# Order of weight prefetch, probability shuffle and adjacency loads on the sync queue, in a fused eight-head graph attention with layer norm

A Trainium2 kernel in raw Bass, reviewed for correctness before it was run.

## The reference

~~~python
import numpy as np
import jax
import jax.numpy as jnp
def _softmax(x, axis=-1):
    return jax.nn.softmax(x, axis=axis)
def _gelu(x):
    return jax.nn.gelu(x, approximate=True)
def _silu(x):
    return jax.nn.silu(x)
def _sigmoid(x):
    return jax.nn.sigmoid(x)
def _layernorm(x, axis=-1, eps=1e-05):
    m = jnp.mean(x, axis=axis, keepdims=True)
    v = jnp.var(x, axis=axis, keepdims=True)
    return (x - m) / jnp.sqrt(v + eps)
def _scatter_add(tgt, idx, src, axis=0):
    return tgt.at[idx].add(src)
def _segment_sum(src, seg, n):
    return jax.ops.segment_sum(src, seg, n)
kernel_name = 'mk_adj_resnorm_d1_adj_r2_cd0312'
def setup_inputs(seed: int=0):
    np.random.seed(seed)
    _w = jnp.asarray
    def _rec_inputs():
        import jax
        import jax.numpy as jnp
        _gk = jax.random.key(seed)
        x = -0.000929 + 1 * jax.random.normal(jax.random.fold_in(_gk, 1), (2048, 256), jnp.float32)
        _a = jax.random.bernoulli(jax.random.fold_in(_gk, 2), 0.00390625, (2048, 2048))
        _af = _a.astype(jnp.float32)
        _af = _af * jax.random.uniform(jax.random.fold_in(_gk, 3), (2048, 2048), jnp.float32, 0.05, 5.22011)
        adj = _af
        return (x, adj)
    x, adj = _rec_inputs()
    def _L0_gnn_setup():
        import jax, jax.numpy as jnp
        import numpy as np
        N = 1024
        HID = 256
        H = 8
        key = jax.random.key(seed)
        ks = jax.random.split(key, 8)
        x = jax.random.normal(ks[0], (N, HID), dtype=jnp.float32)
        sp = jax.random.normal(ks[1], (N, N), dtype=jnp.float32)
        zero_mask = jax.random.uniform(ks[2], (N, N)) < 0.2
        spatial_encoding = jnp.where(zero_mask, 0.0, sp)
        edge_encoding = jax.random.normal(ks[3], (N, N), dtype=jnp.float32)
        s = 1.0 / np.sqrt(HID)
        Wq = jax.random.normal(ks[4], (HID, HID * H), dtype=jnp.float32) * s
        Wk = jax.random.normal(ks[5], (HID, HID * H), dtype=jnp.float32) * s
        Wv = jax.random.normal(ks[6], (HID, HID * H), dtype=jnp.float32) * s
        Wout = jax.random.normal(ks[7], (HID * H, HID), dtype=jnp.float32) * (1.0 / np.sqrt(HID * H))
        return {'x': x, 'spatial_encoding': spatial_encoding, 'edge_encoding': edge_encoding, 'Wq': Wq, 'Wk': Wk, 'Wv': Wv, 'Wout': Wout}
    _L0_gnn_all = _L0_gnn_setup()
    _L0_gnn_in = {k: v for k, v in _L0_gnn_all.items() if k in ('Wq', 'Wk', 'Wv', 'Wout')}
    del _L0_gnn_all
    return {'x': x, 'adj': adj, 'L0_gnn_Wq': _L0_gnn_in['Wq'], 'L0_gnn_Wk': _L0_gnn_in['Wk'], 'L0_gnn_Wv': _L0_gnn_in['Wv'], 'L0_gnn_Wout': _L0_gnn_in['Wout']}
def reference(x, adj, L0_gnn_Wq, L0_gnn_Wk, L0_gnn_Wv, L0_gnn_Wout):
    import jax
    import jax.numpy as jnp
    def _L0_gnn_ref(x, spatial_encoding, edge_encoding, Wq, Wk, Wv, Wout):
        import jax, jax.numpy as jnp
        import numpy as np
        N = 1024
        HID = 256
        H = 8
        n, d = x.shape
        h = Wq.shape[1] // d
        scale = d ** (-0.5)
        q = (x @ Wq).reshape(h, n, d)
        k = (x @ Wk).reshape(h, n, d)
        v = (x @ Wv).reshape(h, n, d)
        a = jnp.einsum('hnd,hmd->hnm', q, k) * scale
        a = a + spatial_encoding + edge_encoding
        mask = spatial_encoding == 0.0
        a = jnp.where(mask, -1000000.0, a)
        a = jax.nn.softmax(a, axis=-1)
        a = jnp.where(mask, 0.0, a)
        out = jnp.einsum('hnm,hmd->hnd', a, v)
        out = out.transpose(1, 0, 2).reshape(n, h * d)
        return out @ Wout
    x = _layernorm(x + _L0_gnn_ref(x, adj, adj, L0_gnn_Wq, L0_gnn_Wk, L0_gnn_Wv, L0_gnn_Wout), axis=-1)
    return x
_drawn_inputs = setup_inputs
def setup_inputs(seed=0):
    import zlib
    import numpy as np
    out = dict(_drawn_inputs(seed))
    spreads = {}
    factors = {}
    for name, (base, spread) in spreads.items():
        noise = np.random.default_rng([zlib.crc32(name.encode()), seed]).standard_normal(out[name].shape)
        drawn = base * np.exp(spread * noise) if base else spread * noise
        out[name] = jnp.asarray(drawn.astype(out[name].dtype))
    for name, factor in factors.items():
        out[name] = (out[name] * factor).astype(out[name].dtype)
    return out
~~~

## The kernel before

This version deadlocked:

~~~text
DeadlockException: Deadlock detected!
simulate(): machine quiescent with 26 timeline(s) still parked — deadlock:
  core 0 I-15168: parked on SemWait { wait: SyncWait { sync_type: semaphore, id: 108, ant_name: Some("w_hi"), wait_mode: sem_ge_imm, wait_value: Some(22), wait_reg: None }, receive_overhead_ns: 35 }
  core 0 I-15170: parked on DeviceAcquire { device: Engine { engine: Pool, component: WAIT_STAGE }, role: OTHER, parts: DeviceParts { mask: 65535, mode: 0 } }
  core 0 I-15172: parked on DeviceAcquire { device: Engine { engine: Pool, component: WAIT_STAGE }, role: OTHER, parts: DeviceParts { mask: 65535, mode: 0 } }
  core 0 I-15174: parked on DeviceAcquire { device: Engine { engine: Pool, component: WAIT_STAGE }, role: OTHER, parts: DeviceParts { mask: 65535, mode: 0 } }
  core 0 I-15176: parked on DeviceAcquire { device: Engine { engine: Pool, component: WAIT_STAGE }, role: OTHER, parts: DeviceParts { mask: 65535, mode: 0 } }
  core 0 I-15178: parked on DeviceAcquire { device: Engine { engine: Pool, component: WAIT_STAGE }, role: OTHER, parts: DeviceParts { mask: 65535, mode: 0 } }
  core 0 I-15180: parked on DeviceAcquire { device: Engine { engine: Pool, component: WAIT_STAGE }, role: OTHER, parts: DeviceParts { mask: 65535, mode: 0 } }
  core 0 I-15182: parked on DeviceAcquire { device: Engine { engine: Pool, component: WAIT_STAGE }, role: OTHER, parts: DeviceParts { mask: 65535, mode: 0 } }
[cut]
~~~

~~~python
from contextlib import ExitStack
import concourse.bass as bass
from concourse import mybir
F32 = mybir.dt.float32
F32R = mybir.dt.float32r
U8 = mybir.dt.uint8
ALU = mybir.AluOpType
ACT = mybir.ActivationFunctionType
AX_X = mybir.AxisListType.X
P = 128
BANK = 512
HI, LO = 0, 1
BIG = 2.0 ** 100
FLOOR = -1.0e6
NO_FLOOR = -(2.0 ** 120)
LOWEST = -3.0e38
EPS = 1e-5
QUAD, QUADS = 32, 4
LAG = 3
RING = 6
SLOTS = 5
def graph_attention_layernorm(nc, x, adj, wq, wk, wv, wout, out):
    N, D = x.shape
    H = wq.shape[1] // D
    C = N // (N // H)
    R = N // H
    KC = D // P
    HALVES = R // P
    TILES = C * HALVES
    BANKS = N // BANK
    TPB = BANK // P
    CHUNKS = N // P
    ALL = H * TILES
    SCALE = float(D) ** -0.5
    assert C == H and KC == 2 and HALVES == 2 and BANKS == 4 and BANK == KC * R and TILES == 16
    with ExitStack() as ctx:
        def sem(name):
            return ctx.enter_context(nc.semaphore(name))
        def sbuf(name, shape, dt=F32, where=ctx):
            return where.enter_context(nc.sbuf_tensor(name, shape, dt))
        m_dram = nc.dram_tensor("m_dram", [TILES, P, N], F32, kind="Internal").ap()
        y_acc = sbuf("y_acc", [P, TILES, D])
        ident = sbuf("ident", [P, P])
        k_split = sbuf("k_split", [P, 2, KC, N], F32R)
        v_split = sbuf("v_split", [P, CHUNKS, 2, D], F32R)
        q_split = [sbuf(f"q_split{i}", [P, 2, KC, R], F32R) for i in range(2)]
        vt_split = [sbuf(f"vt_split{i}", [P, 2, KC, R], F32R) for i in range(2)]
        before = ExitStack()
        raw_places = []
        for i in range(SLOTS + 1):
            sbuf(f"high_place{i}", [P, KC, D], where=before)
            raw_places.append(sbuf(f"raw_w{i}", [P, KC, D], where=before))
        sbuf("high_place_x", [P, HALVES, D], where=before)
        raw_x = sbuf("raw_x", [P, HALVES, D], where=before)
        raw_slot, raw_wout = raw_places[:SLOTS], raw_places[SLOTS]
        before.close()
        w_slot = [sbuf(f"w_slot{i}", [P, 2, KC, D], F32R) for i in range(SLOTS)]
        w_out = sbuf("w_out", [P, 2, KC, D], F32R)
        x_t = sbuf("x_t", [P, 2, KC, R], F32R)
        m_sb = [sbuf(f"m_sb{i}", [P, N]) for i in range(2)]
        t_p = sbuf("t_p", [P, N])
        blocks = [sbuf(f"blocks{i}", [P, N]) for i in range(2)]
        p_turned = sbuf("p_turned", [P, N])
        p_split = [sbuf(f"p_split{i}", [P, 2, N], F32R) for i in range(2)]
        Y_LATE = TILES - 4
        adj_chunk = [y_acc[:, Y_LATE + 2 * i:Y_LATE + 2 * i + 2, :].rearrange("p a d -> p (a d)") for i in range(2)]
        zero_mark = sbuf("zero_mark", [P, BANK], U8)
        small = sbuf("small", [P, 180])
        taken = [0]
        def part_of_small(n):
            taken[0] += n
            return small[:, taken[0] - n:taken[0]]
        maxima = part_of_small(TILES * (BANKS + 1)).rearrange("p (t b) -> p t b", t=TILES)
        neg_max, row_sum, floor_exp, rdenom, count, no_mask = (part_of_small(TILES) for _ in range(6))
        chunk_count = part_of_small(BANKS)
        ln = m_sb[0]
        bn = ln[:, 0:6]
        mean_var = ln[:, 8:8 + 2 * TILES].rearrange("p (t s) -> p t s", s=2)
        var_eps, std, rstd, newton, inv = (ln[:, 64 + i * TILES:64 + (i + 1) * TILES] for i in range(5))
        y_bank = [ctx.enter_context(nc.psum_tensor(f"y_bank{i}", [P, BANK], F32)) for i in range(2)]
        bank = [ctx.enter_context(nc.psum_tensor(f"bank{i}", [P, BANK], F32)) for i in range(RING)]
        ident_filled, ident_ready = sem("ident_filled"), sem("ident_ready")
        x_loaded = sem("x_loaded")
        w_loaded = [sem(f"w_loaded{i}") for i in range(SLOTS)]
        w_hi, w_lo = sem("w_hi"), sem("w_lo")
        wout_loaded, wout_hi, wout_lo = sem("wout_loaded"), sem("wout_hi"), sem("wout_lo")
        y_init, y_late = sem("y_init"), sem("y_late")
        projected, proj_hi = sem("projected"), sem("proj_hi")
        scores_done = sem("scores_done")
        emptied = [sem(f"emptied{i}") for i in range(RING)]
        max_ready, exp_done, floor_done = sem("max_ready"), sem("exp_done"), sem("floor_done")
        turned = sem("turned")
        shuffled = [sem(f"shuffled{i}") for i in range(QUADS)]
        p_hi, p_lo = sem("p_hi"), sem("p_lo")
        denom_ready, rdenom_ready = sem("denom_ready"), sem("rdenom_ready")
        y_done, y_half, y_added = sem("y_done"), sem("y_half"), sem("y_added")
        adj_loaded = [sem(f"adj_loaded{i}") for i in range(2)]
        marked, m_chunk, counted, floor_part, floors = (sem("marked"), sem("m_chunk"), sem("counted"),
                                                        sem("floor_part"), sem("floors"))
        m_stored = sem("m_stored")
        m_loaded = [sem(f"m_loaded{i}") for i in range(2)]
        bn_ready, mv_ready, ln_var, ln_std = sem("bn_ready"), sem("mv_ready"), sem("ln_var"), sem("ln_std")
        ln_step, normed, stored = sem("ln_step"), sem("normed"), sem("stored")
        adj_rows = adj.rearrange("(f p c) j -> c f p j", f=HALVES, c=C)
        x_tokens = x.rearrange("(f p c) e -> f p c e", f=HALVES, c=C)
        out_tokens = out.rearrange("(f p c) e -> f p c e", f=HALVES, c=C)
        y_tokens = y_acc[:].rearrange("p (c f) e -> p f c e", f=HALVES)
        TERMS = [(a, b, k) for k in range(KC) for a, b in ((HI, HI), (HI, LO), (LO, HI))]
        home, nth, fills = {}, {}, [0] * RING
        def give_home(key):
            r = len(home) % RING
            fills[r] += 1
            home[key] = (r, fills[r])
            if key[0] != "s":
                nth[key] = len(nth)
        w_order = {}
        def in_order(key):
            give_home(key)
            if key[0] in ("k", "q", "vt"):
                w_order[key] = len(w_order)
        VALUES_FROM = LAG
        LAST_Q = 2 * (C - 2)
        TURN_X = LAST_Q + 1
        in_order(("x", 0))
        for tau in range(ALL):
            h, t = divmod(tau, TILES)
            if t == 0:
                for c in range(C):
                    in_order(("k", h, c))
                in_order(("q", h, 0))
            if t == VALUES_FROM:
                for c in range(C + 1):
                    if c < C:
                        in_order(("vt", h, c))
                    if c:
                        in_order(("v", h, c - 1))
            for b in range(BANKS):
                in_order(("s", tau, b))
                if b == 1 and t % 2 == 0 and t <= LAST_Q:
                    in_order(("q", h, t // 2 + 1))
                if b == 1 and t == TURN_X and h + 1 < H:
                    in_order(("x", h + 1))
        w_keys = list(w_order)
        def q_slot(h, c):
            return q_split[(h * C + c) % 2]
        def halves(bank_ap):
            return bank_ap[:].rearrange("p (o r) -> p o r", o=2)
        def place_of(key, part):
            kind, h = key[0], key[1]
            if kind == "x":
                return x_t[:, part]
            if kind == "k":
                return k_split[:, part, :, key[2] * R:(key[2] + 1) * R]
            if kind == "q":
                return q_slot(h, key[2])[:, part]
            if kind == "vt":
                return vt_split[key[2] % 2][:, part]
            return v_split[:, key[2] * HALVES:(key[2] + 1) * HALVES, part, :]
        def w_of(key):
            return w_slot[w_order[key] % SLOTS]
        def rows_of(w, h):
            return w[h * R:(h + 1) * R, :].rearrange("(a p) e -> p a e", p=P)
        def quad(i):
            return slice(i * QUAD, (i + 1) * QUAD)
        def by_chunk(ap):
            return ap.rearrange("p (j i b) -> p j i b", i=QUADS, b=QUAD)
        with nc.Block() as block:
            @block.sync
            def _(sp):
                src = {"k": wk, "q": wq, "vt": wv}
                def load_x(h):
                    if h:
                        sp.wait_ge(projected, nth["q", h - 1, C - 1] + 1)
                    sp.dma_start(raw_x[:], rows_of(x, h)).then_inc(x_loaded, 16)
                loaded = [0]
                def load_w(upto):
                    while loaded[0] < min(upto, len(w_keys)):
                        n = loaded[0]
                        loaded[0] = n + 1
                        key = w_keys[n]
                        if n >= SLOTS:
                            sp.wait_ge(projected, nth[w_keys[n - SLOTS]] + 1)
                        columns = src[key[0]].rearrange("(k p) n -> p k n", p=P)[:, :, key[2] * D:(key[2] + 1) * D]
                        sp.dma_start(raw_slot[n % SLOTS][:], columns).then_inc(w_loaded[n % SLOTS], 16)
                def load_w_behind(*key):
                    load_w(w_order[key] + SLOTS + 1)
                def load_wout(h):
                    if h:
                        sp.wait_ge(projected, nth["v", h - 1, C - 1] + 1)
                    sp.dma_start(raw_wout[:], rows_of(wout, h)).then_inc(wout_loaded, 16)
                def load_adj(a):
                    if a >= TILES * BANKS:
                        return
                    t, q = divmod(a, BANKS)
                    if a >= 2:
                        sp.wait_ge(m_chunk, a - 1)
                    sp.dma_start(adj_chunk[a % 2], adj_rows[t // 2, t % 2][:, q * BANK:(q + 1) * BANK]
                                 ).then_inc(adj_loaded[a % 2], 16)
                def store_m(t):
                    sp.wait_ge(m_chunk, (t + 1) * BANKS)
                    if t:
                        sp.wait_ge(m_stored, 16 * t)
                    sp.dma_start(m_dram[t], m_sb[t % 2][:]).then_inc(m_stored, 16)
                def shuffle(tau, i):
                    if i == 0:
                        sp.wait_ge(turned, tau + 1)
                    if tau:
                        sp.wait_ge(p_lo, 4 * (tau - 1) + i + 1)
                    for j in range(QUADS):
                        sp.dma_start(p_turned[quad(j), i * BANK:(i + 1) * BANK],
                                     blocks[tau % 2][quad(i), j * BANK:(j + 1) * BANK]).then_inc(shuffled[i], 16)
                load_x(0)
                load_w(2)
                load_adj(0)
                load_w(3)
                load_adj(1)
                load_w(SLOTS)
                for a in range(2, BANKS):
                    load_w_behind("k", 0, a - 2)
                    load_adj(a)
                for c in range(2, 6):
                    load_w_behind("k", 0, c)
                load_wout(0)
                for tau in range(ALL + 1):
                    h, t = divmod(tau, TILES)
                    if h == 0:
                        store_m(t)
                        if t == 1:
                            for f in range(HALVES):
                                sp.dma_start(y_tokens[:, f, :Y_LATE // 2], x_tokens[f][:, :Y_LATE // 2]
                                             ).then_inc(y_init, 16)
                        if t == TILES - 1:
                            for f in range(HALVES):
                                sp.dma_start(y_tokens[:, f, Y_LATE // 2:], x_tokens[f][:, Y_LATE // 2:]
                                             ).then_inc(y_late, 16)
                    opens, sums = tau < ALL and t == 0, t == VALUES_FROM
                    if opens:
                        if h:
                            load_wout(h)
                        load_w_behind("k", h, 2)
                    if sums:
                        load_w_behind("vt", h, 1)
                    for i in range(QUADS):
                        if tau:
                            shuffle(tau - 1, i)
                        if h == 0 and t + 1 < TILES:
                            load_adj((t + 1) * BANKS + i)
                        if opens:
                            load_w_behind("k", h, 3 + i)
                        if sums:
                            load_w_behind("vt", h, 2 + i)
                    if opens:
                        load_w_behind("q", h, 0)
                    if sums:
                        load_w_behind("vt", h, C - 1)
                    if tau < ALL and t % 2 == 0 and t <= LAST_Q:
                        load_w_behind("q", h, t // 2 + 1)
                    if t == LAST_Q and h + 1 < H:
                        load_x(h + 1)
                assert loaded[0] == len(w_keys)
                def store_out(first, stop):
                    for f in range(HALVES):
                        sp.dma_start(out_tokens[f][:, first:stop], y_tokens[:, f, first:stop]).then_inc(stored, 16)
                sp.wait_ge(normed, 8)
                store_out(0, 4)
                sp.wait_ge(normed, TILES - 2)
                store_out(4, C - 1)
                for f in range(HALVES):
                    sp.wait_ge(normed, TILES - 1 + f)
                    sp.dma_start(out_tokens[f][:, C - 1], y_tokens[:, f, C - 1]).then_inc(stored, 16)
                sp.wait_ge(stored, 16 * 3 * HALVES)
            @block.tensor
            def _(pe):
                def own(key):
                    r, fill = home[key]
                    if fill > 1:
                        pe.wait_ge(emptied[r], fill - 1)
                    return bank[r]
                def wait_emptied(key):
                    r, fill = home[key]
                    pe.wait_ge(emptied[r], fill)
                def project(key, left, right):
                    dst = own(key)
                    for o in range(2):
                        for i, (a, b, k) in enumerate(TERMS):
                            mm = nc.tensor.matmul(dst[:, o * R:(o + 1) * R], left[:, a, k, o * P:(o + 1) * P],
                                                  right[:, b, k, :], start=(i == 0), stop=(i == len(TERMS) - 1))
                    mm.then_inc(projected, 1)
                def project_x(key):
                    pe.wait_ge(w_lo, w_order[key] + 1)
                    project(key, w_of(key), x_t)
                def turn_x(h):
                    dst = own(("x", h))
                    pe.wait_ge(x_loaded, 16 * (h + 1))
                    for kc in range(KC):
                        for f in range(HALVES):
                            mm = nc.tensor.transpose(dst[:, kc * R + f * P:kc * R + (f + 1) * P],
                                                     raw_x[:, f, kc * P:(kc + 1) * P], ident[:])
                    mm.then_inc(projected, 1)
                def scores(tau, b):
                    h, t = divmod(tau, TILES)
                    f = t % 2
                    dst = own(("s", tau, b))
                    q = q_slot(h, t // 2)
                    if b == 0 and f == 0:
                        wait_emptied(("q", h, t // 2))
                    if t == 0:
                        wait_emptied(("k", h, 2 * b))
                        wait_emptied(("k", h, 2 * b + 1))
                    for i, (a, kk, k) in enumerate(TERMS):
                        mm = nc.tensor.matmul(dst[:], q[:, a, k, f * P:(f + 1) * P],
                                              k_split[:, kk, k, b * BANK:(b + 1) * BANK],
                                              start=(i == 0), stop=(i == len(TERMS) - 1))
                    mm.then_inc(scores_done, 1)
                def values(tau, g):
                    h, t = divmod(tau, TILES)
                    y = y_bank[tau % 2]
                    if g == 0:
                        pe.wait_ge(p_lo, 4 * (tau + 1))
                        if tau >= 2:
                            pe.wait_ge(y_added, tau - 1)
                    if t == 0:
                        wait_emptied(("v", h, 2 * g))
                        wait_emptied(("v", h, 2 * g + 1))
                    for j in range(TPB * g, TPB * (g + 1)):
                        hi, lo = (p_split[tau % 2][:, part, j * P:(j + 1) * P] for part in (HI, LO))
                        first, last = j == 0, j == CHUNKS - 1
                        if first:
                            nc.tensor.matmul(y[:], hi, v_split[:, j].rearrange("p s d -> p (s d)"),
                                             start=True, stop=False)
                        nc.tensor.matmul(y[:, 0:D], lo, v_split[:, j, HI], start=False, stop=False)
                        if not first:
                            mm = nc.tensor.matmul(y[:], hi, v_split[:, j].rearrange("p s d -> p (s d)"),
                                                  start=False, stop=last)
                    if g == BANKS - 1:
                        mm.then_inc(y_done, 1)
                pe.wait_ge(ident_ready, 1)
                turn_x(0)
                wait_emptied(("x", 0))
                for tau in range(ALL + LAG):
                    h, t = divmod(tau, TILES)
                    if tau < ALL and t == 0:
                        if h:
                            wait_emptied(("x", h))
                        for c in range(C):
                            project_x(("k", h, c))
                        project_x(("q", h, 0))
                    if tau < ALL and t == VALUES_FROM:
                        pe.wait_ge(wout_lo, h + 1)
                        for c in range(C + 1):
                            if c < C:
                                project_x(("vt", h, c))
                            if c:
                                wait_emptied(("vt", h, c - 1))
                                project(("v", h, c - 1), vt_split[(c - 1) % 2], w_out)
                    for g in range(BANKS):
                        if tau < ALL:
                            scores(tau, g)
                            if g == 1 and t % 2 == 0 and t <= LAST_Q:
                                project_x(("q", h, t // 2 + 1))
                            if g == 1 and t == TURN_X and h + 1 < H:
                                turn_x(h + 1)
                        if tau >= LAG:
                            values(tau - LAG, g)
            @block.gpsimd
            def _(pool):
                nc.gpsimd.memset(t_p[:, 0:P], 1.0).then_inc(ident_filled, 1)
                pool.wait_ge(ident_filled, 1)
                nc.gpsimd.affine_select(out=ident[:], in_=t_p[:, 0:P], compare_op=ALU.is_equal, fill=0.0, base=0,
                                        pattern=[[-1, P]], channel_multiplier=1).then_inc(ident_ready, 1)
                split = [0]
                def lo_w(upto):
                    while split[0] < min(upto, len(w_keys)):
                        n = split[0]
                        split[0] = n + 1
                        w = w_slot[n % SLOTS]
                        pool.wait_ge(w_hi, n + 1)
                        nc.gpsimd.tensor_tensor(w[:, LO], raw_slot[n % SLOTS][:], w[:, HI].bitcast(F32),
                                                ALU.subtract).then_inc(w_lo, 1)
                def lo_wout(h):
                    pool.wait_ge(wout_hi, h + 1)
                    nc.gpsimd.tensor_tensor(w_out[:, LO], raw_wout[:], w_out[:, HI].bitcast(F32),
                                            ALU.subtract).then_inc(wout_lo, 1)
                def lo_p(tau, i):
                    hi, lo = (by_chunk(p_split[tau % 2][:, part])[:, :, i, :] for part in (HI, LO))
                    pool.wait_ge(p_hi, 4 * tau + i + 1)
                    nc.gpsimd.tensor_tensor(lo, p_turned[:, i * BANK:(i + 1) * BANK].rearrange(
                        "p (j b) -> p j b", b=QUAD), hi.bitcast(F32), ALU.subtract).then_inc(p_lo, 1)
                lo_w(3)
                for tau in range(ALL + LAG):
                    h, t = divmod(tau, TILES)
                    if tau < ALL and t == 0:
                        for c in range(C):
                            lo_w(w_order["k", h, c] + 4)
                            if c % 2 == 1 and tau:
                                lo_p(tau - 2, c // 2)
                        lo_w(w_order["q", h, 0] + 4)
                        lo_wout(h)
                    if tau < ALL and t == VALUES_FROM:
                        for c in range(C):
                            lo_w(w_order["vt", h, c] + 4)
                            if c % 2 == 1:
                                lo_p(tau - 2, c // 2)
                    for i in range(QUADS):
                        if 2 <= tau < ALL + 2 and not (tau < ALL and t in (0, VALUES_FROM)):
                            lo_p(tau - 2, i)
                    if tau < ALL and t % 2 == 0 and t <= LAST_Q:
                        lo_w(w_order["q", h, t // 2 + 1] + 5)
            @block.scalar
            def _(act):
                split = [0]
                def hi_w(upto):
                    while split[0] < min(upto, len(w_keys)):
                        n = split[0]
                        split[0] = n + 1
                        w = w_slot[n % SLOTS]
                        act.wait_ge(w_loaded[n % SLOTS], 16 * (n // SLOTS + 1))
                        nc.scalar.activation(w[:, HI], raw_slot[n % SLOTS][:], ACT.Copy).then_inc(w_hi, 1)
                def hi_wout(h):
                    act.wait_ge(wout_loaded, 16 * (h + 1))
                    nc.scalar.activation(w_out[:, HI], raw_wout[:], ACT.Copy).then_inc(wout_hi, 1)
                def hi_of(key):
                    act.wait_ge(projected, nth[key] + 1)
                    nc.scalar.activation(place_of(key, HI), halves(bank[home[key][0]]), ACT.Copy,
                                         scale=SCALE / 2 if key[0] == "q" else 1.0).then_inc(proj_hi, 1)
                def exp_tile(tau):
                    t = tau % TILES
                    act.wait_ge(max_ready, tau + 1)
                    nc.scalar.activation(t_p[:], t_p[:], ACT.Exp, bias=neg_max[:, t:t + 1], scale=1.0,
                                         accum_out=row_sum[:, t:t + 1]).then_inc(exp_done, 1)
                    nc.scalar.activation(floor_exp[:, t:t + 1], maxima[:, t, BANKS:BANKS + 1], ACT.Exp,
                                         bias=neg_max[:, t:t + 1], scale=1.0).then_inc(floor_done, 1)
                def hi_p(tau, i):
                    if i == 0 and tau >= 2:
                        act.wait_ge(y_done, tau - 1)
                    act.wait_ge(shuffled[i], 64 * (tau + 1))
                    nc.scalar.activation(by_chunk(p_split[tau % 2][:, HI])[:, :, i, :],
                                         p_turned[:, i * BANK:(i + 1) * BANK].rearrange("p (j b) -> p j b", b=QUAD),
                                         ACT.Copy).then_inc(p_hi, 1)
                def sqrt_of(part, tiles):
                    act.wait_ge(ln_var, part + 1)
                    nc.scalar.activation(std[:, tiles], var_eps[:, tiles], ACT.Sqrt).then_inc(ln_std, 1)
                def load_m(tau):
                    if tau == TILES:
                        act.wait_ge(m_stored, 16 * TILES)
                    act.dma_start(m_sb[tau % 2][:], m_dram[tau % TILES]).then_inc(m_loaded[tau % 2], 16)
                hi_of(("x", 0))
                hi_w(3)
                for tau in range(ALL + LAG):
                    h, t = divmod(tau, TILES)
                    if 1 <= tau <= ALL:
                        exp_tile(tau - 1)
                    if TILES <= tau + 1 < ALL:
                        load_m(tau + 1)
                    if tau < ALL and t == 0:
                        for c in range(C):
                            hi_of(("k", h, c))
                            hi_w(w_order["k", h, c] + 4)
                            if c % 2 == 1 and tau:
                                hi_p(tau - 2, c // 2)
                        hi_of(("q", h, 0))
                        hi_w(w_order["q", h, 0] + 4)
                        hi_wout(h)
                    if tau < ALL and t == VALUES_FROM:
                        for c in range(C + 1):
                            if c < C:
                                hi_of(("vt", h, c))
                                hi_w(w_order["vt", h, c] + 4)
                            if c:
                                hi_of(("v", h, c - 1))
                            if c % 2 == 1:
                                hi_p(tau - 2, c // 2)
                    for i in range(QUADS):
                        if 2 <= tau < ALL + 2 and not (tau < ALL and t in (0, VALUES_FROM)):
                            hi_p(tau - 2, i)
                    if tau < ALL and t % 2 == 0 and t <= LAST_Q:
                        hi_of(("q", h, t // 2 + 1))
                        hi_w(w_order["q", h, t // 2 + 1] + 5)
                    if t == TURN_X and h + 1 < H:
                        hi_of(("x", h + 1))
                sqrt_of(0, slice(0, TILES - 1))
                sqrt_of(1, slice(TILES - 1, TILES))
            @block.vector
            def _(dve):
                def lo_of(key):
                    r = home[key][0]
                    dve.wait_ge(proj_hi, nth[key] + 1)
                    hi = place_of(key, HI).bitcast(F32)
                    if key[0] == "q":
                        nc.vector.scalar_tensor_tensor(out=place_of(key, LO), in0=halves(bank[r]), scalar=SCALE / 2,
                                                       in1=hi, op0=ALU.mult, op1=ALU.subtract
                                                       ).then_inc(emptied[r], 1)
                    else:
                        nc.vector.tensor_tensor(place_of(key, LO), halves(bank[r]), hi, ALU.subtract
                                                ).then_inc(emptied[r], 1)
                def score(tau, b):
                    r, t = home["s", tau, b][0], tau % TILES
                    dve.wait_ge(scores_done, BANKS * tau + b + 1)
                    if b == 0 and tau >= TILES:
                        dve.wait_ge(m_loaded[tau % 2], 16 * (tau // 2 - TILES // 2 + 1))
                    if b == 0 and tau:
                        dve.wait_ge(turned, tau)
                    if tau < TILES:
                        dve.wait_ge(m_chunk, (tau + 1) * BANKS)
                    nc.vector.tensor_tensor_reduce(out=t_p[:, b * BANK:(b + 1) * BANK], in0=bank[r][:],
                                                   in1=m_sb[tau % 2][:, b * BANK:(b + 1) * BANK], scale=2.0,
                                                   scalar=LOWEST, op0=ALU.add, op1=ALU.max,
                                                   accum_out=maxima[:, t, b:b + 1]).then_inc(emptied[r], 1)
                def row_max(tau):
                    t = tau % TILES
                    for b in range(BANKS):
                        r, fill = home["s", tau, b]
                        dve.wait_ge(emptied[r], fill)
                    if tau < TILES:
                        dve.wait_ge(floors, tau + 1)
                    nc.vector.tensor_reduce(neg_max[:, t:t + 1], maxima[:, t], AX_X, ALU.max,
                                            negate=True).then_inc(max_ready, 1)
                def turn(tau):
                    if tau >= 2:
                        for i in range(QUADS):
                            dve.wait_ge(shuffled[i], 64 * (tau - 1))
                    dve.wait_ge(exp_done, tau + 1)
                    nc.vector.transpose(blocks[tau % 2][:].rearrange("p (q j b) -> p j q b", q=QUADS, b=QUAD),
                                        t_p[:].rearrange("p (j q b) -> p j q b", q=QUADS, b=QUAD)
                                        ).then_inc(turned, 1)
                def denominator(tau):
                    t = tau % TILES
                    dve.wait_ge(floor_done, tau + 1)
                    nc.vector.scalar_tensor_tensor(out=row_sum[:, t:t + 1], in0=floor_exp[:, t:t + 1],
                                                   scalar=count[:, t:t + 1], in1=row_sum[:, t:t + 1],
                                                   op0=ALU.mult, op1=ALU.add).then_inc(denom_ready, 1)
                    dve.wait_ge(denom_ready, tau + 1)
                    nc.vector.reciprocal(rdenom[:, t:t + 1], row_sum[:, t:t + 1]).then_inc(rdenom_ready, 1)
                def add_y(tau):
                    t = tau % TILES
                    y = y_acc[:, t, :]
                    if tau == 0:
                        dve.wait_ge(y_init, 32)
                    if tau == Y_LATE:
                        dve.wait_ge(y_late, 32)
                    dve.wait_ge(rdenom_ready, tau + 1)
                    dve.wait_ge(y_done, tau + 1)
                    nc.vector.scalar_tensor_tensor(out=y, in0=y_bank[tau % 2][:, 0:D], scalar=rdenom[:, t:t + 1], in1=y,
                                                   op0=ALU.mult, op1=ALU.add).then_inc(y_half, 1)
                    dve.wait_ge(y_half, tau + 1)
                    nc.vector.scalar_tensor_tensor(out=y, in0=y_bank[tau % 2][:, D:2 * D], scalar=rdenom[:, t:t + 1],
                                                   in1=y, op0=ALU.mult, op1=ALU.add).then_inc(y_added, 1)
                def build(t, q):
                    a = t * BANKS + q
                    rows = BANK // C
                    dve.wait_ge(adj_loaded[a % 2], 16 * (a // 2 + 1))
                    if a:
                        dve.wait_ge(m_chunk, a)
                    nc.vector.tensor_scalar(zero_mark[:], adj_chunk[a % 2], 0.0, None, ALU.is_equal, ALU.add,
                                            accum_out=chunk_count[:, q:q + 1]).then_inc(marked, 1)
                    if q == 0 and t >= 2:
                        dve.wait_ge(m_stored, 16 * (t - 1))
                    dve.wait_ge(marked, a + 1)
                    nc.vector.scalar_tensor_tensor(
                        out=m_sb[t % 2][:].rearrange("p (c r) -> p c r", c=C)[:, :, q * rows:(q + 1) * rows],
                        in0=zero_mark[:].rearrange("p (r c) -> p c r", c=C), scalar=-BIG,
                        in1=adj_chunk[a % 2].rearrange("p (r c) -> p c r", c=C),
                        op0=ALU.mult, op1=ALU.add).then_inc(m_chunk, 1)
                    if q == BANKS - 1:
                        nc.vector.tensor_reduce(count[:, t:t + 1], chunk_count, AX_X, ALU.add).then_inc(counted, 1)
                        dve.wait_ge(counted, t + 1)
                        nc.vector.tensor_scalar(no_mask[:, t:t + 1], count[:, t:t + 1], 0.0, NO_FLOOR,
                                                ALU.is_equal, ALU.mult).then_inc(floor_part, 1)
                        dve.wait_ge(floor_part, t + 1)
                        nc.vector.tensor_scalar(maxima[:, t, BANKS:BANKS + 1], no_mask[:, t:t + 1], FLOOR, None,
                                                ALU.add).then_inc(floors, 1)
                def moments(t):
                    dve.wait_ge(y_added, (H - 1) * TILES + t + 1)
                    if t:
                        dve.wait_ge(mv_ready, t)
                    nc.vector.bn_stats(bn, y_acc[:, t, :]).then_inc(bn_ready, 1)
                    dve.wait_ge(bn_ready, t + 1)
                    nc.vector.bn_aggr(mean_var[:, t, :], bn).then_inc(mv_ready, 1)
                def all_vars(part, tiles):
                    dve.wait_ge(mv_ready, tiles.stop)
                    nc.vector.tensor_scalar(var_eps[:, tiles], mean_var[:, tiles, 1], EPS, None,
                                            ALU.add).then_inc(ln_var, 1)
                def inverse_std(part, tiles):
                    dve.wait_ge(ln_std, part + 1)
                    nc.vector.reciprocal(rstd[:, tiles], std[:, tiles]).then_inc(ln_step, 1)
                    dve.wait_ge(ln_step, 5 * part + 1)
                    nc.vector.tensor_tensor(newton[:, tiles], rstd[:, tiles], rstd[:, tiles],
                                            ALU.mult).then_inc(ln_step, 1)
                    dve.wait_ge(ln_step, 5 * part + 2)
                    nc.vector.tensor_tensor(inv[:, tiles], newton[:, tiles], var_eps[:, tiles],
                                            ALU.mult).then_inc(ln_step, 1)
                    dve.wait_ge(ln_step, 5 * part + 3)
                    nc.vector.tensor_scalar(newton[:, tiles], inv[:, tiles], -0.5, 1.5, ALU.mult,
                                            ALU.add).then_inc(ln_step, 1)
                    dve.wait_ge(ln_step, 5 * part + 4)
                    nc.vector.tensor_tensor(inv[:, tiles], newton[:, tiles], rstd[:, tiles],
                                            ALU.mult).then_inc(ln_step, 1)
                    dve.wait_ge(ln_step, 5 * part + 5)
                def normalise(first, stop):
                    for t in range(first, stop):
                        nc.vector.tensor_scalar(y_acc[:, t, :], y_acc[:, t, :], mean_var[:, t, 0:1], inv[:, t:t + 1],
                                                ALU.subtract, ALU.mult).then_inc(normed, 1)
                lo_of(("x", 0))
                for tau in range(ALL + LAG + 1):
                    h, t = divmod(tau, TILES)
                    if tau > LAG:
                        add_y(tau - LAG - 1)
                        if tau - LAG - 1 >= (H - 1) * TILES:
                            moments((tau - LAG - 1) % TILES)
                    if tau < ALL and t == 0:
                        lo_of(("k", h, 0))
                        if tau:
                            lo_of(("k", h, 1))
                            turn(tau - 1)
                        else:
                            build(0, 0)
                            lo_of(("k", h, 1))
                        for c in range(2, C):
                            lo_of(("k", h, c))
                            if tau == 0 and c % 2 == 0:
                                build(0, c // 2)
                        lo_of(("q", h, 0))
                    elif tau < ALL and t == VALUES_FROM:
                        lo_of(("vt", h, 0))
                        turn(tau - 1)
                        for c in range(1, C + 1):
                            if c < C:
                                lo_of(("vt", h, c))
                            lo_of(("v", h, c - 1))
                            if tau < TILES and c % 2 == 0:
                                build(t + 1, c // 2 - 1)
                    elif 1 <= tau <= ALL:
                        turn(tau - 1)
                    for b in range(BANKS):
                        if tau < ALL:
                            score(tau, b)
                            if b == 0 and tau:
                                denominator(tau - 1)
                            if b == 2 and t % 2 == 0 and t <= LAST_Q:
                                lo_of(("q", h, t // 2 + 1))
                            if b == 2 and t == TURN_X and h + 1 < H:
                                lo_of(("x", h + 1))
                            if b == BANKS - 1:
                                row_max(tau)
                            if tau + 1 < TILES and t != VALUES_FROM:
                                build(t + 1, b)
                    if tau == ALL:
                        denominator(tau - 1)
                all_vars(0, slice(0, TILES - 1))
                all_vars(1, slice(TILES - 1, TILES))
                inverse_std(0, slice(0, TILES - 1))
                normalise(0, TILES - 1)
                inverse_std(1, slice(TILES - 1, TILES))
                normalise(TILES - 1, TILES)
_INS = ["x", "adj", "L0_gnn_Wq", "L0_gnn_Wk", "L0_gnn_Wv", "L0_gnn_Wout"]
def kernel(**inputs):
    import numpy as _np
    import concourse.bacc as _bacc
    from concourse.bass_utils import run_bass_kernel_spmd as _run
    nc = _bacc.Bacc("TRN2", target_bir_lowering=False, num_devices=1)
    arrays, args = {}, []
    for name in _INS:
        a = _np.ascontiguousarray(inputs[name])
        arrays[f"in_{name}_dram"] = a
        args.append(nc.dram_tensor(f"in_{name}_dram", a.shape, mybir.dt.from_np(a.dtype), kind="ExternalInput").ap())
    args.append(nc.dram_tensor("out_0_dram", inputs["x"].shape, F32, kind="ExternalOutput").ap())
    graph_attention_layernorm(nc, *args)
    r = _run(nc, [arrays], core_ids=[0])
    return r.results[0]["out_0_dram"]
~~~

## The change

The kernel runs eight heads of masked attention as 128 pipelined row tiles, with weights streamed through five slots and each probability tile turned by a vector transpose plus quadrant DMAs. The edit changes the sync queue's order at the two busy tiles of each head. The loads that follow the key and value projections are now issued before each `shuffle(tau - 1, i)`. The weight splits on the scalar and Pool engines that `lo_p(tau - 2, i)` stands behind then no longer depend on `shuffle(tau - 1, i)`, which waits for that same `lo_p`.

~~~diff
--- before.py
+++ after.py
@@ -240,16 +240,16 @@
                         load_w_behind("k", h, 2)
                     if sums:
                         load_w_behind("vt", h, 1)
                     for i in range(QUADS):
+                        if opens:
+                            load_w_behind("k", h, 3 + i)
+                        if sums:
+                            load_w_behind("vt", h, 2 + i)
                         if tau:
                             shuffle(tau - 1, i)
                         if h == 0 and t + 1 < TILES:
                             load_adj((t + 1) * BANKS + i)
-                        if opens:
-                            load_w_behind("k", h, 3 + i)
-                        if sums:
-                            load_w_behind("vt", h, 2 + i)
                     if opens:
                         load_w_behind("q", h, 0)
                     if sums:
                         load_w_behind("vt", h, C - 1)
~~~

## The check

The check is the build for the chip, then a run in the instruction-level simulator with its race detector on. The run must end, and the outputs must be finite and agree with the reference within bounds. The ways it can end:

A. it passes
B. a data race: two accesses to the same memory (SBUF, PSUM or DRAM) that nothing orders, a PSUM bank conflict among them
C. a semaphore race: a wait that different increments can meet, or an increment or clear that is not ordered with a wait and can change what the wait sees
D. deadlock or hang: instructions wait on each other for ever, whether the build finds the cycle, the simulator stops, or the run times out
E. NaN or inf turns up in an output or on the way
F. wrong values: finite, but they differ from the reference by more than the check allows
G. a read of memory that was never written or still holds another tile's data, or an access out of bounds
H. the build refuses the kernel: no space, an operand or instruction that the hardware rules do not allow, or a check of the builder such as low-precision accumulation
I. the chip stops the program with an error

## The review, before the run

**The old cycle.** At `t == VALUES_FROM`, h = 0, the value weights are n = 11..18. Before `lo_p(1, 3)`, Pool runs `lo_w(w_order["vt", 0, 7] + 4)`, so it needs n = 21 and waits for `w_hi` 22. The old queue loaded n = 21 only after `shuffle(2, 3)`, which waits for `p_lo` 8, and that comes from `lo_p(1, 3)`. This matches the reported stop.

**The new order at t = 3.** Before shuffle i, n up to 18+i is loaded. Pool needs n up to 15+2i before `lo_p(tau - 2, i)`, so i = 3 gives 21 against 21. The added wait is for `projected` of vt(2+i). PE reaches it without shuffle(tau-1): `hi_p` and `turn` use that shuffle only at later tiles.

The builds for h = 0 need the adjacency loads that now sit behind vt2..vt5. DVE asks for them after emptying vt2, vt4, vt6 and v7, so no cycle forms.

**The new order at t = 0.** With B = 24h, n up to B+8+i is loaded and Pool needs B+4+2i, so i = 3 gives 11 against 10. The added waits are for k3..k6, which need `w_lo` up to B+7. Pool reaches that before its last `lo_p`. At tau = 0 only n = 11 moves ahead of `load_adj(7)`, and it waits for k6, which does not need that chunk.

**Even tiles.** `load_w_behind("q", ...)` stays one ahead of the `+ 5` splits.

**Checked and safe**
- Weight slots: load n waits for `projected` of n-5.
- `raw_x`: reloaded only after q(h,7).
- `p_turned`: region i is rewritten after `p_lo` of the previous tile.
- `blocks`: `turn` waits `64 * (tau - 1)`, which is four whole DMAs per tile.
- `p_split`: guarded by `y_done`. `y_bank`: guarded by `y_added`.
- `k_split`, `vt_split` and `v_split`: PE order and `projected` protect each reuse.
- Six-bank ring: each `own` waits for the fill six places earlier.
- `adj_chunk` lies over `y_acc` tiles 12..15. `y_late` loads them after `m_chunk` 64.
- Empty rows: the floor gives denominator 2048 and output 0.

**The place that deserves the least trust: layer-norm scratch in `m_sb[0]`.** `ln = m_sb[0]`, `bn = ln[:, 0:6]`, and `mean_var` takes columns 8..39. This would be sound after the last score, but `moments` runs inside the tile loop under `if tau - LAG - 1 >= (H - 1) * TILES`. With H = 8 and TILES = 16 it starts at tau = 116, while `score` uses `m_sb[tau % 2]` until tau = 127.

At tau = 116 the mask tile for that same trip is in `m_sb[0]` or on its way. ACT issued `load_m(116)` at its tau = 115, after `max_ready` 115. DVE waits for that DMA only in `score(116, 0)`, which comes after `moments(0)`. Before `bn_stats`, DVE waits for `rdenom_ready`, `y_done` and `y_added`, and none of them follows from the DMA's completion. The Trainium skill's DMA page says a transfer has landed only once its full semaphore count has arrived. The DMA write of `m_sb[0]` and the `bn_stats` write to columns 0..5 are therefore unordered.

The conflict repeats. `load_m(118)` waits for `max_ready` 117, and `moments(1)` follows `row_max(116)` on DVE, so the two run side by side.

The data is also damaged even with lucky timing. Statistics replace mask columns in even tiles. Later `load_m` calls, up to 126, erase the early `mean_var` entries. Most mask entries are -2^100, so a variance read from there makes `Sqrt` take a negative value and gives NaN. The old deadlock at tau = 3 hid all of this. A race detector should object at about tau = 116, before any output is compared.

A: 3%
B: 76%
C: 2%
D: 6%
E: 6%
F: 4%
G: 1%
H: 1%
I: 1%

Forecast: B

## The result

The version failed with a data race.

~~~text
RaceCondition: Single-core race (core 0)
WRITE(m_sb0) without proper synchronization with prior op WRITE(m_sb0) that updates m_loaded0 to 816, but this WRITE only waited on m_loaded0 >= 800. The prior op is SDMA packets on HWDGE queue of Activation (qActDynamicHW) engines 0,1,2,3,4,5,6,7,8,9,10,11,12,13,14,15 (#100 on engine 0).
Prior Instruction I-18864 : ACT DMACopy out=[dt.float32@m_sb0_set:[[2048, 128], [1, 2048]]] in=[dt.float32@m_dram_set+1048576:[[2048, 128], [1, 2048]]] queue=qActDynamicHW mode=Copy oob_is_err=True cce_op=AluOpType.bypass single_packet=False ant_dge_precooked=True  update:S[m_loaded0]+=16
Current Instruction I-23560 : DVE BNStats wait:S[y_added]>=113 out=[dt.float32@m_sb0_set:[[2048, 128], [1, 6]]] in=[dt.float32@y_acc_set:[[4096, 128], [1, 256]]]  update:S[bn_ready]++1
~~~

## The repair

A later version passed the same check. Against the failing version:

~~~diff
--- before.py
+++ after.py
@@ -73,7 +73,7 @@
         maxima = part_of_small(TILES * (BANKS + 1)).rearrange("p (t b) -> p t b", t=TILES)
         neg_max, row_sum, floor_exp, rdenom, count, no_mask = (part_of_small(TILES) for _ in range(6))
         chunk_count = part_of_small(BANKS)
-        ln = m_sb[0]
+        ln = sbuf("ln", [P, 144])
         bn = ln[:, 0:6]
         mean_var = ln[:, 8:8 + 2 * TILES].rearrange("p (t s) -> p t s", s=2)
         var_eps, std, rstd, newton, inv = (ln[:, 64 + i * TILES:64 + (i + 1) * TILES] for i in range(5))
~~~

## Why

**The fault.** The layer-norm scratch shares memory with a mask buffer that is still in use:

- `ln = m_sb[0]`, with `bn = ln[:, 0:6]` and `mean_var` in columns 8 to 39.
- `score` reads `m_sb[tau % 2]` on every trip up to tau = 127, and `load_m` refills the two buffers ahead of it.
- `moments` runs inside the same loop, under `if tau - LAG - 1 >= (H - 1) * TILES`. With H = 8, TILES = 16 and LAG = 3 it starts at tau = 116, eleven trips before the last score.

**How the message comes about.** Loads of `m_sb[0]` through `m_loaded0` are those for tau = 16, 18, and so on. A count of 816 is the 51st, which is tau = 16 + 2·50 = 116.

ACT issues `load_m(116)` on its trip 115. By then `exp_tile(114)` has waited for `max_ready` 115.

DVE's last wait on this semaphore before that is in `score(114, 0)`: 16·(57 − 8 + 1) = 800. Its wait for 816 stands in `score(116, 0)`.

In DVE code order on trip 116, `add_y(112)` comes first, then `moments(0)`, then `score(116, 0)`. `moments(0)` waits for `y_added` 7·16 + 0 + 1 = 113, the wait printed on the `BNStats`. That wait implies nothing about the mask DMA. The `BNStats` write to six columns and the DMA write to all 2048 are therefore unordered, as the tool says, with 800 waited for and 816 outstanding.

**More than a missing wait.** Waiting for the DMA before `bn_stats` would order this pair, but the sharing would remain. `score(116, 0)` would then read statistics in place of mask values in the first columns.

Later loads also replace every column of `m_sb[0]`. The last is `load_m(126)`, issued after `max_ready` 125. `moments(0)` to `moments(8)` stand before `row_max(124)` in DVE order, so their `mean_var` entries are overwritten before `all_vars` reads them. What the failing version would have output was not run.

**The repair.** Its single line, `ln = sbuf("ln", [P, 144])`, gives the scratch its own memory. The size fits: the last of the five 16-column parts ends at 64 + 5·16 = 144. After it, no DMA writes the statistics and no statistic writes a mask. It cures the fault, and the later version passed the same check.

**Lines that have nothing to do with it.** The edit under review moved `load_w_behind` ahead of `shuffle` and `load_adj` in the sync queue. It touches neither `ln` nor `moments`. The line `ln = m_sb[0]` was already in the version before.

That version stopped with Pool parked on `w_hi` 22, the split of weight 21, which Pool reaches at tau = 3. In Pool's order that split stands before `lo_p(1, 3)`. In the old sync order, `shuffle(2, 3)` stood before the load of weight 21 and waited for `p_lo` 8, which `lo_p(1, 3)` gives. With the new order the run got as far as tau = 116, so the old stop was gone and the hidden fault could appear.

**Not settled.** The printed report shows one pair, the `BNStats` against the load. The collisions on later trips follow from the code but were not reported.

## On a chip

It would do harm on a chip. The code makes later mask loads overwrite the statistics of the first tiles whatever the timing. The Trainium skill's DMA page says that only the full semaphore count shows that a transfer has landed, so the `BNStats` and mask writes can also land in either order.

## The review in hindsight

The review forecast the right letter and named the place. The deciding step was to treat the alias as a question of lifetime: it noted that sharing "would be sound after the last score", then computed from H, TILES and LAG that `moments` starts at tau = 116 while `score` uses `m_sb` until 127.

It then checked the waits on `rdenom_ready`, `y_done` and `y_added` in front of `bn_stats` and found that none follows from the DMA's completion. Its pair, `load_m(116)` against the write to columns 0..5, is the pair in the tool's message.

It also did not stop at the edited lines. It closed the old cycle with numbers, then looked at code that the earlier stop at tau = 3 had kept from running.

Two statements go further than the evidence. "Statistics replace mask columns" stands under "even with lucky timing", yet it depends on the load landing before the statistics are written. That a variance read from the mask "gives NaN" was put as fact, but no run shows it. The overwriting of early `mean_var` entries does follow from the code.

## What to carry to other kernels

When a buffer is reused as scratch, compute the first trip that writes the scratch and the last trip that loads or reads the old contents. A lagged pipeline can start its final phase while earlier stages still run. For each scratch write, find the wait that covers the latest DMA issued into that memory; a wait later in the same engine's order does not count. When a change removes a deadlock, review the code behind the old stopping point as if it were new, since the stopped run did not reach it.
